# A change to a kernel

A Trainium2 kernel in Tile for eight cores. Each change is traced through the code before it is run; then its result is given, and at the end why.

## The reference

~~~python
import numpy as np
import jax
import jax.numpy as jnp
def _softmax(x, axis=-1):
    return jax.nn.softmax(x, axis=axis)
def _gelu(x):
    return jax.nn.gelu(x, approximate=True)
def _silu(x):
    return jax.nn.silu(x)
def _sigmoid(x):
    return jax.nn.sigmoid(x)
def _layernorm(x, axis=-1, eps=1e-05):
    m = jnp.mean(x, axis=axis, keepdims=True)
    v = jnp.var(x, axis=axis, keepdims=True)
    return (x - m) / jnp.sqrt(v + eps)
def _scatter_add(tgt, idx, src, axis=0):
    return tgt.at[idx].add(src)
def _segment_sum(src, seg, n):
    return jax.ops.segment_sum(src, seg, n)
kernel_name = 'mk_rec_standalone_d1_rec_r8_7e6605'
def setup_float32(seed: int=0):
    np.random.seed(seed)
    _w = jnp.asarray
    def _rec_inputs():
        import jax
        import jax.numpy as jnp
        _rk = jax.random.key(0)
        r_emb_inputs = 7.22013e-05 + 1.00017 * jax.random.normal(jax.random.fold_in(_rk, 1), (2048, 16, 256), jnp.float32)
        return r_emb_inputs
    r_emb_inputs = _rec_inputs()
    def _L0_rec_setup():
        import jax, jax.numpy as jnp
        import numpy as np
        NUM_FIELDS = 16
        EMBED = 256
        BATCH = 256
        NUM_PAIRS = NUM_FIELDS * (NUM_FIELDS - 1) // 2
        key = jax.random.key(0)
        k1, k2, k3 = jax.random.split(key, 3)
        emb_inputs = jax.random.normal(k1, (BATCH, NUM_FIELDS, EMBED), dtype=jnp.float32)
        bound = 1.0 / np.sqrt(NUM_PAIRS)
        weight = jax.random.uniform(k2, (NUM_PAIRS, EMBED, EMBED), dtype=jnp.float32, minval=-bound, maxval=bound)
        bias = jax.random.uniform(k3, (NUM_PAIRS, EMBED), dtype=jnp.float32, minval=-bound, maxval=bound)
        return {'emb_inputs': emb_inputs, 'weight': weight, 'bias': bias}
    _L0_rec_all = _L0_rec_setup()
    _L0_rec_in = {k: v for k, v in _L0_rec_all.items() if k in ('weight', 'bias')}
    del _L0_rec_all
    return {'r_emb_inputs': r_emb_inputs, 'L0_rec_weight': _L0_rec_in['weight'], 'L0_rec_bias': _L0_rec_in['bias']}
def reference_float32(r_emb_inputs, L0_rec_weight, L0_rec_bias):
    import jax
    import jax.numpy as jnp
    def _L0_rec_ref(emb_inputs, weight, bias):
        import jax, jax.numpy as jnp
        import numpy as np
        NUM_FIELDS = 16
        EMBED = 256
        BATCH = 256
        NUM_PAIRS = NUM_FIELDS * (NUM_FIELDS - 1) // 2
        row_idx, col_idx = np.triu_indices(NUM_FIELDS, k=1)
        p = emb_inputs[:, row_idx]
        q = emb_inputs[:, col_idx]
        out = jnp.einsum('bpe,pef->bpf', p, weight) * q + bias
        return out
    y = _L0_rec_ref(r_emb_inputs, L0_rec_weight, L0_rec_bias)
    return y
_drawn_inputs = setup_float32
def setup_float32(seed=0):
    import zlib
    import numpy as np
    out = dict(_drawn_inputs(seed))
    spreads = {}
    factors = {}
    for name, (base, spread) in spreads.items():
        noise = np.random.default_rng([zlib.crc32(name.encode()), seed]).standard_normal(out[name].shape)
        drawn = base * np.exp(spread * noise) if base else spread * noise
        out[name] = jnp.asarray(drawn.astype(out[name].dtype))
    for name, factor in factors.items():
        out[name] = (out[name] * factor).astype(out[name].dtype)
    return out
def setup_inputs():
    return {k: jnp.asarray(v).astype(jnp.bfloat16) for k, v in setup_float32(0).items()}
def reference(**inputs):
    out = reference_float32(**{k: v.astype(jnp.float32) for k, v in inputs.items()})
    return jax.tree.map(lambda v: v.astype(jnp.bfloat16), out)
~~~

## The kernel

This version passes the check below.

~~~python
from concourse import mybir
from concourse.libnrt import (
    PhysicalAddress,
    get_dma_mask_from_physical,
    logical_to_physical_core_id,
)
from concourse.masks import make_identity
F, E, P = 16, 256, 128
PAIRS = [(i, j) for i in range(F) for j in range(i + 1, F)]
NP = len(PAIRS)
BT = 2
CH = 4
ROUNDS = [(0, 2), (2, 2)] + [(p, CH) for p in range(4, NP, CH)]
NR = len(ROUNDS)
NS = 3
NW = 8
AHEAD = 6
NL = 3
BF = mybir.dt.bfloat16
F32 = mybir.dt.float32
MUL, ADD = mybir.AluOpType.mult, mybir.AluOpType.add
NARM = 256
def input_shard_spec():
    return {"r_emb_inputs": (("core_a", "core_b", "hbm"), None, None)}
def segments(p0, n):
    out = []
    for p in range(p0, p0 + n, 2):
        (i0, j0), (i1, j1) = PAIRS[p], PAIRS[p + 1]
        out.append((p, [(0, 2, i0, j0)] if i0 == i1 else [(0, 1, i0, j0), (1, 1, i1, j1)]))
    return out
def blocks(ap):
    return ap.rearrange("p (b n e) -> p b n e", b=BT, e=E)
def kernel(tc, ins, outs):
    nc = tc.nc
    x, w, bias = ins["r_emb_inputs"], ins["L0_rec_weight"], ins["L0_rec_bias"]
    out = outs[0]
    POOL, SP = mybir.EngineType.Pool, mybir.EngineType.SP
    with (
        tc.sbuf_pool(name="const", bufs=1) as const,
        tc.sbuf_pool(name="res", bufs=4) as rpool,
        tc.sbuf_pool(name="tmp", bufs=4) as tpool,
        tc.psum_pool(name="ps", bufs=4) as ps,
        tc.psum_pool(name="psb", bufs=2) as psb,
        tc.psum_pool(name="pst", bufs=2) as pst,
    ):
        bias_sb = const.tile([NP, E], BF, name="bias_sb")
        cuts = [0, 3, 9, F]
        xs = [
            [const.tile([P, f1 - f0, E], BF, name=f"x{b}_{f0}") for f0, f1 in zip(cuts, cuts[1:])]
            for b in range(BT)
        ]
        xT = const.tile([P, F - 1, 2, BT * P], BF, name="xT")
        slots = [
            [const.tile([P, BT * CH * E], BF, name=f"slot{p}_{s}") for s in range(NS)]
            for p in range(1, 8)
        ]
        w0 = const.tile([P, ROUNDS[0][1], 2, E], BF, name="w0")
        wt = [const.tile([P, CH * 2 * E], BF, name=f"wt{k}") for k in range(NW)]
        ident = const.tile([P, P], BF, name="ident")
        def field(b, j, n=1):
            s = max(k for k in range(3) if cuts[k] <= j)
            n = min(n, cuts[s + 1] - j)
            return xs[b][s][:, j - cuts[s] : j - cuts[s] + n], n
        def wview(c):
            if c == 0:
                return w0[:]
            n = ROUNDS[c][1]
            return wt[(c - 1) % NW][:, : n * 2 * E].rearrange("p (n k f) -> p n k f", k=2, f=E)
        def wflat(c):
            return wt[(c - 1) % NW][:, : ROUNDS[c][1] * 2 * E]
        def load_x(eng, b, s):
            eng.dma_start(out=xs[b][s][:], in_=x[b * P : (b + 1) * P, cuts[s] : cuts[s + 1]])
        def load_w(eng, c):
            p0, n = ROUNDS[c]
            eng.dma_start(out=wview(c), in_=w[p0 : p0 + n].rearrange("n (p k) f -> p n k f", k=2))
        make_identity(nc, ident[:])
        done_T = set()
        def transpose_field(i):
            if i in done_T:
                return
            done_T.add(i)
            pt = pst.tile([P, 2, BT * P], BF, name="pt")
            for b in range(BT):
                v = field(b, i)[0][:, 0].rearrange("p (e k) -> p k e", k=2)
                for k in range(2):
                    nc.tensor.transpose(pt[:, k, b * P : (b + 1) * P], v[:, k], ident[:])
            nc.scalar.copy(xT[:, i], pt[:])
        def compute(c, res):
            p0, n = ROUNDS[c]
            wv = wview(c)
            for p, segs in segments(p0, n):
                for _, _, i, _ in segs:
                    transpose_field(i)
                r = p - p0
                bp = psb.tile([P, 2, E], F32, name="bp")
                for h in range(2):
                    nc.tensor.matmul(
                        bp[:, h],
                        lhsT=ident[:NP, p + h : p + h + 1].broadcast_to([NP, P]),
                        rhs=bias_sb[:],
                        start=True,
                        stop=True,
                    )
                bb = tpool.tile([P, 2, E], BF, name="bb")
                nc.scalar.copy(bb[:], bp[:])
                for b in range(BT):
                    acc = ps.tile([P, 2, E], F32, name="acc")
                    for o, m, i, j in segs:
                        for k in range(2):
                            nc.tensor.matmul(
                                acc[:, o : o + m],
                                lhsT=xT[:, i, k, b * P : (b + 1) * P],
                                rhs=wv[:, r + o : r + o + m, k],
                                start=k == 0,
                                stop=k == 1,
                            )
                    t = tpool.tile([P, 2, E], BF, name="t")
                    for o, m, i, j in segs:
                        while m:
                            q, d = field(b, j, m)
                            nc.vector.tensor_tensor(t[:, o : o + d], acc[:, o : o + d], q, MUL)
                            o, m, j = o + d, m - d, j + d
                    nc.vector.tensor_tensor(res[:, b, r : r + 2], t[:], bb[:], ADD)
        with tc.collective(
            replica_groups=[list(range(8))],
            shared_outs=[t[:] for s in slots for t in s] + [t[:] for t in wt],
            sems=7 * NS + NW + NS + NL,
        ) as cc:
            rsem = [cc.sems[r * NS : (r + 1) * NS] for r in range(7)]
            wsem = cc.sems[7 * NS : 7 * NS + NW]
            credit, lsem = cc.sems[7 * NS + NW : -NL], cc.sems[-NL:]
            def announce_w(c):
                cc.wait_inc(wsem[(c - 1) % NW], 16, acquire=[wflat(c)])
            load_x(nc.sync, 0, 0)
            load_x(nc.scalar, 1, 0)
            load_w(nc.sync, 0)
            nc.scalar.dma_start(out=bias_sb[:], in_=bias[:, :])
            load_x(nc.sync, 0, 1)
            load_x(nc.scalar, 1, 1)
            for arm in tc.SwitchCoreId([POOL, SP], n=NARM):
                for c in range(1, AHEAD):
                    if arm.logical % 8 == 0:
                        announce_w(c)
                    else:
                        load_w(nc.sync, c)
            load_x(nc.sync, 0, 2)
            load_x(nc.scalar, 1, 2)
            sent = {}
            for c, (p0, n) in enumerate(ROUNDS):
                size = BT * n * E
                full = rpool.tile([P, BT * CH * E], BF, name="res")
                res = full[:, :size]
                compute(c, blocks(res))
                s = c % NS
                for a, arm in enumerate(tc.SwitchCoreId([POOL, SP], n=NARM)):
                    lg = arm.logical
                    rank, first = lg % 8, lg - lg % 8
                    def target(r):
                        dst = logical_to_physical_core_id(first + r, arm.node_id_4, trn_type="TRN2")
                        pa = PhysicalAddress.from_phys(dst)
                        return pa, get_dma_mask_from_physical(arm.pa.phys, dst)
                    def note(inc, buf=None):
                        entry = sent.setdefault((a, c), [0, []])
                        entry[0] += inc
                        if buf is not None:
                            entry[1].append(buf)
                    def drained(k):
                        inc, held = sent.pop((a, k), (0, []))
                        if inc:
                            cc.wait_inc(lsem[k % NL], inc, acquire_for_writing=held, block_collective=True)
                    def send(r, dst, src, sem):
                        pa, mask = target(r)
                        cc.remote_dma(
                            dst,
                            src,
                            remote_sem=sem,
                            local_sem=lsem[c % NL],
                            pid=pa.pnc,
                            routing_id=pa.rid,
                            dma_engine_mask=mask,
                        )
                        note(mask.bit_count(), src)
                    def signal(r, sem, release):
                        pa, mask = target(r)
                        cc.remote_sem_update(
                            sem,
                            local_sem=lsem[c % NL],
                            pid=pa.pnc,
                            routing_id=pa.rid,
                            dma_engine_mask=mask & -mask,
                            release=release,
                        )
                        note(1)
                    if rank == 0:
                        if c + AHEAD < NR:
                            announce_w(c + AHEAD)
                        order = range(8) if c < 2 else [*range(1, 8), 0]
                        for r in order:
                            src = res if r == 0 else slots[r - 1][s][:, :size]
                            if r:
                                cc.wait_inc(rsem[r - 1][s], 16 if r < 4 else 8, acquire=[src])
                            row = r * BT * P
                            nc.sync.dma_start(
                                out=out[row : row + BT * P, p0 : p0 + n, :].rearrange(
                                    "(b p) n e -> p b n e", p=P
                                ),
                                in_=blocks(src),
                            )
                        drained(c - 2)
                        if c + NS < NR:
                            for r in range(1, 8):
                                rel = [slots[r - 1][s][:, :size]]
                                if r == 1 and c:
                                    rel.append(wflat(c))
                                signal(r, credit[s], rel)
                    else:
                        if c + AHEAD < NR:
                            load_w(nc.sync, c + AHEAD)
                        dst = slots[rank - 1][s][:, :size]
                        if c >= NS:
                            cc.wait_inc(
                                credit[s], 1, acquire_for_writing=[slots[rank - 1][s][:]], block_collective=True
                            )
                        drained(c - 2)
                        send(0, dst, res, rsem[rank - 1][s])
                        if rank == 1:
                            for k in {0: [1, 2, 3], 1: [4, 5, 6]}.get(c, [c + 5]):
                                if k < NR:
                                    send(0, wflat(k), wflat(k), wsem[(k - 1) % NW])
                    if c == NR - 1:
                        drained(c - 1)
                        drained(c)
~~~

## The check

Each version is built for the chip and then run in the instruction-level simulator with its race detector on. The run must end, and the outputs must be finite and agree with the reference within bounds. A version can fail by a data race, a semaphore race, a deadlock, NaN or inf, wrong values, a read of memory that it has not written, or a refusal by the build. The simulator fills memory that was never written with NaN and refuses most reads of bytes that still belong to an earlier tile. Tile gives a tile its slot at its first write; tiles of one tag take their slots in the order in which the code first writes them, while other ready work may be reordered; a deadlock over slots is found when the kernel is built.

## Change 1, to the kernel above

~~~diff
--- before.py
+++ after.py
@@ -14,12 +14,17 @@
 NR = len(ROUNDS)
 NS = 3
 NW = 8
-AHEAD = 6
+GROUPS = [[0, 1]] + [[c] for c in range(2, NR)]
+NOWN = 2
+LOADS = {0: [3, 4], 1: [5, 6], 2: [7, 8]}
+PUSHES = {0: [2], 1: [3, 4], 2: [5, 6], 3: [7, 8]}
+EARLY = 8
 NL = 3
 BF = mybir.dt.bfloat16
 F32 = mybir.dt.float32
 MUL, ADD = mybir.AluOpType.mult, mybir.AluOpType.add
 NARM = 256
+NWARM = 5
 def input_shard_spec():
     return {"r_emb_inputs": (("core_a", "core_b", "hbm"), None, None)}
 def segments(p0, n):
@@ -54,7 +59,9 @@
             [const.tile([P, BT * CH * E], BF, name=f"slot{p}_{s}") for s in range(NS)]
             for p in range(1, 8)
         ]
-        w0 = const.tile([P, ROUNDS[0][1], 2, E], BF, name="w0")
+        w01 = [const.tile([P, ROUNDS[c][1], 2, E], BF, name=f"w_{c}") for c in range(NOWN)]
+        gate = const.tile([P, 8], BF, name="gate")
+        warm = const.tile([P, 512], BF, name="warm")
         wt = [const.tile([P, CH * 2 * E], BF, name=f"wt{k}") for k in range(NW)]
         ident = const.tile([P, P], BF, name="ident")
         def field(b, j, n=1):
@@ -62,29 +69,43 @@
             n = min(n, cuts[s + 1] - j)
             return xs[b][s][:, j - cuts[s] : j - cuts[s] + n], n
         def wview(c):
-            if c == 0:
-                return w0[:]
+            if c < NOWN:
+                return w01[c][:]
             n = ROUNDS[c][1]
-            return wt[(c - 1) % NW][:, : n * 2 * E].rearrange("p (n k f) -> p n k f", k=2, f=E)
+            return wt[(c - NOWN) % NW][:, : n * 2 * E].rearrange("p (n k f) -> p n k f", k=2, f=E)
         def wflat(c):
-            return wt[(c - 1) % NW][:, : ROUNDS[c][1] * 2 * E]
+            return wt[(c - NOWN) % NW][:, : ROUNDS[c][1] * 2 * E]
         def load_x(eng, b, s):
             eng.dma_start(out=xs[b][s][:], in_=x[b * P : (b + 1) * P, cuts[s] : cuts[s + 1]])
         def load_w(eng, c):
             p0, n = ROUNDS[c]
             eng.dma_start(out=wview(c), in_=w[p0 : p0 + n].rearrange("n (p k) f -> p n k f", k=2))
+        nc.vector.memset(warm[:], 0.0)
         make_identity(nc, ident[:])
+        wp = ps.tile([P, 2, E], F32, name="acc")
+        for _ in range(NWARM):
+            nc.tensor.matmul(
+                wp[:].rearrange("p n e -> p (n e)"), lhsT=warm[:, :P], rhs=warm[:], start=True, stop=True
+            )
         done_T = set()
         def transpose_field(i):
             if i in done_T:
                 return
             done_T.add(i)
-            pt = pst.tile([P, 2, BT * P], BF, name="pt")
+            if i:
+                pt = pst.tile([P, 2, BT * P], BF, name="pt")
             for b in range(BT):
+                if not i:
+                    pt = pst.tile([P, 2, BT * P], BF, name="pt")
+                cols = slice(b * P, (b + 1) * P)
                 v = field(b, i)[0][:, 0].rearrange("p (e k) -> p k e", k=2)
                 for k in range(2):
-                    nc.tensor.transpose(pt[:, k, b * P : (b + 1) * P], v[:, k], ident[:])
-            nc.scalar.copy(xT[:, i], pt[:])
+                    nc.tensor.transpose(pt[:, k, cols], v[:, k], ident[:])
+                if not i:
+                    copy = nc.scalar.copy if b else nc.vector.tensor_copy
+                    copy(xT[:, i, :, cols], pt[:, :, cols])
+            if i:
+                nc.scalar.copy(xT[:, i], pt[:])
         def compute(c, res):
             p0, n = ROUNDS[c]
             wv = wview(c)
@@ -130,37 +151,42 @@
             wsem = cc.sems[7 * NS : 7 * NS + NW]
             credit, lsem = cc.sems[7 * NS + NW : -NL], cc.sems[-NL:]
             def announce_w(c):
-                cc.wait_inc(wsem[(c - 1) % NW], 16, acquire=[wflat(c)])
+                cc.wait_inc(wsem[(c - NOWN) % NW], 16, acquire=[wflat(c)])
             load_x(nc.sync, 0, 0)
-            load_x(nc.scalar, 1, 0)
-            load_w(nc.sync, 0)
+            load_w(nc.scalar, 0)
+            load_x(nc.sync, 1, 0)
             nc.scalar.dma_start(out=bias_sb[:], in_=bias[:, :])
+            nc.scalar.copy(gate[:, :4], warm[:, :4])
+            load_w(nc.sync, 1)
             load_x(nc.sync, 0, 1)
-            load_x(nc.scalar, 1, 1)
+            load_x(nc.sync, 1, 1)
             for arm in tc.SwitchCoreId([POOL, SP], n=NARM):
-                for c in range(1, AHEAD):
-                    if arm.logical % 8 == 0:
+                if arm.logical % 8 == 0:
+                    for c in range(NOWN, EARLY + 1):
                         announce_w(c)
-                    else:
-                        load_w(nc.sync, c)
-            load_x(nc.sync, 0, 2)
-            load_x(nc.scalar, 1, 2)
+                else:
+                    load_w(nc.sync, NOWN)
             sent = {}
-            for c, (p0, n) in enumerate(ROUNDS):
-                size = BT * n * E
-                full = rpool.tile([P, BT * CH * E], BF, name="res")
-                res = full[:, :size]
-                compute(c, blocks(res))
-                s = c % NS
+            for g, group in enumerate(GROUPS):
+                res = {}
+                for c in group:
+                    full = rpool.tile([P, BT * CH * E], BF, name="res")
+                    res[c] = full[:, : BT * ROUNDS[c][1] * E]
+                    compute(c, blocks(res[c]))
+                    if c == 0:
+                        for b in range(BT):
+                            nc.vector.memset(xs[b][2][:, 0, :1], 0.0)
+                            load_x(nc.scalar, b, 2)
                 for a, arm in enumerate(tc.SwitchCoreId([POOL, SP], n=NARM)):
                     lg = arm.logical
                     rank, first = lg % 8, lg - lg % 8
+                    sem = lsem[g % NL]
                     def target(r):
                         dst = logical_to_physical_core_id(first + r, arm.node_id_4, trn_type="TRN2")
                         pa = PhysicalAddress.from_phys(dst)
                         return pa, get_dma_mask_from_physical(arm.pa.phys, dst)
                     def note(inc, buf=None):
-                        entry = sent.setdefault((a, c), [0, []])
+                        entry = sent.setdefault((a, g), [0, []])
                         entry[0] += inc
                         if buf is not None:
                             entry[1].append(buf)
@@ -168,65 +194,86 @@
                         inc, held = sent.pop((a, k), (0, []))
                         if inc:
                             cc.wait_inc(lsem[k % NL], inc, acquire_for_writing=held, block_collective=True)
-                    def send(r, dst, src, sem):
+                    def send(r, dst, src, rsem):
                         pa, mask = target(r)
                         cc.remote_dma(
                             dst,
                             src,
-                            remote_sem=sem,
-                            local_sem=lsem[c % NL],
+                            remote_sem=rsem,
+                            local_sem=sem,
                             pid=pa.pnc,
                             routing_id=pa.rid,
                             dma_engine_mask=mask,
                         )
                         note(mask.bit_count(), src)
-                    def signal(r, sem, release):
+                    def signal(r, rsem, release):
                         pa, mask = target(r)
                         cc.remote_sem_update(
-                            sem,
-                            local_sem=lsem[c % NL],
+                            rsem,
+                            local_sem=sem,
                             pid=pa.pnc,
                             routing_id=pa.rid,
                             dma_engine_mask=mask & -mask,
                             release=release,
                         )
                         note(1)
-                    if rank == 0:
-                        if c + AHEAD < NR:
-                            announce_w(c + AHEAD)
-                        order = range(8) if c < 2 else [*range(1, 8), 0]
-                        for r in order:
-                            src = res if r == 0 else slots[r - 1][s][:, :size]
-                            if r:
-                                cc.wait_inc(rsem[r - 1][s], 16 if r < 4 else 8, acquire=[src])
-                            row = r * BT * P
+                    def land(r, c):
+                        return slots[r - 1][c % NS][:, : BT * ROUNDS[c][1] * E]
+                    def store(r, c, src):
+                        p0, n = ROUNDS[c]
+                        row = r * BT * P
+                        for b0, b1 in [(0, 1), (1, 2)] if c == r == 0 else [(0, BT)]:
                             nc.sync.dma_start(
-                                out=out[row : row + BT * P, p0 : p0 + n, :].rearrange(
+                                out=out[row + b0 * P : row + b1 * P, p0 : p0 + n, :].rearrange(
                                     "(b p) n e -> p b n e", p=P
                                 ),
-                                in_=blocks(src),
+                                in_=blocks(src)[:, b0:b1],
                             )
-                        drained(c - 2)
-                        if c + NS < NR:
+                    loads = LOADS.get(g, [g + 1 + 6])
+                    if rank == 0:
+                        if g not in LOADS:
+                            for k in loads:
+                                if k < NR:
+                                    announce_w(k)
+                        if g == 0:
+                            for c in group:
+                                store(0, c, res[c])
+                        for c in group:
                             for r in range(1, 8):
-                                rel = [slots[r - 1][s][:, :size]]
-                                if r == 1 and c:
-                                    rel.append(wflat(c))
-                                signal(r, credit[s], rel)
+                                src = land(r, c)
+                                cc.wait_inc(rsem[r - 1][c % NS], 16 if r < 4 else 8, acquire=[src])
+                                store(r, c, src)
+                            if g:
+                                store(0, c, res[c])
+                        drained(g - 2)
+                        for c in group:
+                            if c + NS < NR:
+                                for r in range(1, 8):
+                                    rel = [land(r, c)]
+                                    if r == 1 and c >= NOWN:
+                                        rel.append(wflat(c))
+                                    signal(r, credit[c % NS], rel)
                     else:
-                        if c + AHEAD < NR:
-                            load_w(nc.sync, c + AHEAD)
-                        dst = slots[rank - 1][s][:, :size]
-                        if c >= NS:
-                            cc.wait_inc(
-                                credit[s], 1, acquire_for_writing=[slots[rank - 1][s][:]], block_collective=True
-                            )
-                        drained(c - 2)
-                        send(0, dst, res, rsem[rank - 1][s])
+                        if g in LOADS:
+                            c = group[0]
+                            nc.sync.dma_start(out=gate[:, 4:8], in_=res[c][:, :4])
+                        for k in loads:
+                            if k < NR:
+                                load_w(nc.sync, k)
+                        drained(g - 2)
+                        for c in group:
+                            if c >= NS:
+                                cc.wait_inc(
+                                    credit[c % NS],
+                                    1,
+                                    acquire_for_writing=[slots[rank - 1][c % NS][:]],
+                                    block_collective=True,
+                                )
+                            send(0, land(rank, c), res[c], rsem[rank - 1][c % NS])
                         if rank == 1:
-                            for k in {0: [1, 2, 3], 1: [4, 5, 6]}.get(c, [c + 5]):
+                            for k in PUSHES.get(g, [g + 1 + 5]):
                                 if k < NR:
-                                    send(0, wflat(k), wflat(k), wsem[(k - 1) % NW])
-                    if c == NR - 1:
-                        drained(c - 1)
-                        drained(c)
+                                    send(0, wflat(k), wflat(k), wsem[(k - NOWN) % NW])
+                    if g == len(GROUPS) - 1:
+                        drained(g - 1)
+                        drained(g)
~~~

### Trace

1. Hunks in order.
 - Constants: `AHEAD` goes; `GROUPS`, `NOWN = 2`, `LOADS`, `PUSHES`, `EARLY = 8`, `NWARM` arrive.
 - Tiles: `w0` becomes `w01[0..1]`; `gate` (16 B per partition) and `warm` (1 KiB) are new.
 - `wview`/`wflat` index `wt[(c - 2) % 8]`.
 - Warm-up: a memset and five matmuls into a PSUM tile of tag `acc`.
 - `transpose_field(0)` uses one `pt` per batch half, copied by VectorE or ScalarE.
 - Prologue: loads reordered, a gate copy added, early announces of rounds 2..8 on rank 0 and one early load elsewhere.
 - Main loop: by group; rounds 0 and 1 share an arm; `load_x(.., b, 2)` follows round 0 behind a memset.
 - Arms: `lsem[g % NL]`, `land`, `store`, and the tables for loads and pushes.

2. Sizes. `NP` = 120, so `NR` = 2 + 29 = 31 and `GROUPS` has 30 entries; for g >= 1 the round is c = g + 1. SBUF growth is w_1 (2·2·256·2 = 2048 B), 16 B and 1024 B: small. PSUM: `ps` has 4 banks ([2,256] fp32 = 2 KiB), `psb` 2 and `pst` 2 (2·256·2 B = 1 KiB, padded to a bank); 8 banks, unchanged.

3. Warm-up. Is `warm` written before it is read? `nc.vector.memset(warm[:], 0.0)` precedes the matmuls and the gate copy. The output is 512 fp32 columns, one bank, with `start=True`. `wp` takes the first `acc` slot and has no reader; its release depends on its matmuls only. The bf16 operands are legal. Closed.

4. `transpose_field(0)`. Each half writes `pt[:, k, cols]` and copies exactly `pt[:, :, cols]`. Two slots carry the two halves, so the VectorE and ScalarE reads are in different banks. Unwritten columns of `pt` are not read. The output rows are 128 bf16, even and contiguous, as the Trainium skill's PSUM page asks of 2-byte transposes. Closed.

5. `load_x(.., 2)` after round 0. Fields 9..15 are first needed as q by round 3 (pairs 8..11 are (0,9)..(0,12)). The memset writes one element of `xs[b][2]` and the load overwrites the whole tile, a tracked write after write. Rounds 0 and 1 use fields 0..4. Closed.

6. Gate. `gate[:, :4]` comes from `warm`; `gate[:, 4:8]` comes from `res[c][:, :4]` by DMA after compute. Nothing reads it. Legal.

7. Group 0 slots and credits. Rounds 0 and 1 land in slots 0 and 1, round 2 in slot 2; the first credit waits are at c = 3 (credit[0]) and c = 4 (credit[1]). Rank 0 signals both in its g = 0 arm. `lsem[g % 3]` is drained at g + 2 before reuse at g + 3, and the last group drains g - 1 and g. `res` has 4 slots and group 0 takes two. Closed.

8. Reuse of `wt` across cores. Rank 1 pushes c + 5 in round c >= 5, into the slot of round c - 3. The credit wait of round c is met by rank 0's signal of round c - 3, which releases `wflat(c - 3)`. For g = 4: c = 5, push 10 into `wt[0]`, round 2's slot, after credit from round 2. Closed.

9. Do the tables cover every round? Loads: early 2; g = 0 gives 3, 4; g = 1 gives 5, 6; g = 2 gives 7, 8; g = 3 uses `[g + 1 + 6]` = 10. Pushes: 2; 3, 4; 5, 6; 7, 8; then g = 4 gives `[g + 1 + 5]` = 10. Announces: 2..8 early, then g = 3 gives 10. Round 9 is in none of them. Its view is `wt[(9 - 2) % 8]` = `wt[7]`, whose first writer is round 17, loaded at g = 10. `compute(9, ..)` runs at g = 8 and reads `wt[7]` with nothing having filled it, on every core. If a run reaches round 9, it multiplies unwritten bytes, NaN in the simulator. The former formulas had no gap: loads 1..5 then c + 6 from 6, pushes 1..6 then c + 5 from 7.

10. Does a run reach round 9? Early arm of rank 0: `for c in range(NOWN, EARLY + 1): announce_w(c)`, each `cc.wait_inc(wsem[(c - NOWN) % NW], 16, acquire=[wflat(c)])`, inside `SwitchCoreId([POOL, SP])`, ahead of the g = 0 arm. Who increments?
 - c = 2: rank 1 at g = 0. c = 3, 4: rank 1 at g = 1 (round 2). Neither needs a credit.
 - c = 5, 6: rank 1 at g = 2 (round 3), after `cc.wait_inc(credit[c % NS], 1, .., block_collective=True)` on credit[0].
 - c = 7, 8: rank 1 at g = 3 (round 4), after credit[1].

11. Who gives credit[0]? Rank 0, with `signal(r, credit[c % NS], rel)` in its g = 0 arm, after the stores of the landed slots, since `rel` holds `land(r, c)`. That arm comes after the early arm on the same two engines.
 - If the waits stand on Pool, they precede rank 0's remote signals there.
 - If they stand on SP, they precede `nc.sync.dma_start(out=out[..])`, and the release of the slot cannot come before the store that reads it.
 Either way, rank 0 waits on `wsem[3]` (round 5) while rank 1, before its push of round 5, waits on credit[0], which rank 0 has not sent.

12. Would the earlier arrangement have met the same cycle? It announced 1..5 early, and rank 1 pushed those in rounds 0 and 1, before any credit wait. Later, `announce_w(c + 6)` in round c was met by a push in round c + 1, whose credit came from round c - 2, already signalled. So the old order is free of the cycle even with blocking waits; the new one moves announces for rounds 5..8 ahead of the credits they depend on.

13. Could the wait be passive? `block_collective=True` is absent from `announce_w`, so the wait might hold only users of `wflat(c)` rather than the remote queue. The printed lines do not show how it is lowered; the switch names only Pool and SP as engines that can carry it, and step 11 covers both as in-order queues. If it were deferred to readers, step 9 would be the failure instead.

14. How far do the others get? Ranks 2..7 also stop at credit[0] in round 3; `res` has four buffers, so with no drain, compute stops a few rounds later, before round 9. The hang therefore precedes the unwritten read.

15. Weighing. The tables' hole at round 9 is certain once reached, so a pass is nearly excluded. The credit cycle between rank 0's early waits and rank 1's round 3 is met earlier, if the announce waits hold their queue. The forecast is a hang first, with NaN from `wt[7]` as the alternative.

Verdict before the run: it deadlocks (chance of passing: 3 in 100).

### Result

The version read memory that it had not written, or went out of bounds.

~~~text
concourse.bass_interp.WorkerFailure: Worker process crashed during simulation: 2 (exit code 1)
Worker 2 raised RuntimeError: Attempt to read data for sbuf tensor wt7_152 (id: 46) accessed memory that's uninitialized
~~~

## Trying a fix

Step 9 found this fault. The uninitialized tensor `wt7_152` in the message is `wt[7]`, the buffer of round 9, which no load, push or announce covers. Worker 2 is likely the core with rank 1. The repair must add round 9 to all three schedules.

~~~diff
--- before.py
+++ after.py
@@ -17,7 +17,7 @@
 GROUPS = [[0, 1]] + [[c] for c in range(2, NR)]
 NOWN = 2
-LOADS = {0: [3, 4], 1: [5, 6], 2: [7, 8]}
-PUSHES = {0: [2], 1: [3, 4], 2: [5, 6], 3: [7, 8]}
-EARLY = 8
+LOADS = {0: [3, 4], 1: [5, 6], 2: [7, 8, 9]}
+PUSHES = {0: [2], 1: [3, 4], 2: [5, 6], 3: [7, 8, 9]}
+EARLY = 9
 NL = 3
 BF = mybir.dt.bfloat16
~~~

Round 9 is the first user of `wt[7]`, so its load at g = 2, push at g = 3 and early announce need no credit. Round 17 follows round 9's credit. The early waits only declare counts, so they hold no engine. Group 3 now makes four transfers on `lsem[0]`, as round 0 did before the change. The remaining risk is a race or wrong values that the unwritten read hid in the later rounds; the recounted schedules show none. Chance of passing: 88 in 100.

The patched version passed the check.

The run confirms that round 9 now arrives and that nothing else in the simulated kernel fails; the patched version was not run on a chip. The patch cures the fault and gives up no part of the change: it adds one load to group 2, one push to group 3 and one early announce on rank 0. By the code the push could also stand in group 4, as `4: [9, 10]` in `PUSHES` (not run). No run tested the three table edits apart.

## Why change 1 failed

A matmul may read a buffer only after a write, here a load or an arrival, has filled it; that refusal is the checker's rule. Before the change, fallbacks that joined their starting lists without a gap protected every round. All three schedules must be mended together: an announce on rank 0 without rank 1's push would declare a count that never comes.

A chip would be harmed, by the code alone: round 9's matmuls would take whatever bytes its buffer held, giving wrong outputs for four pairs (not run).

The trace in hindsight. Step 9 found the real cause, with the right round and slot, but step 15 ranked it second. Step 10's list of which group pushes which round is true. The first wrong step is 11: it treated `cc.wait_inc(wsem[(c - NOWN) % NW], 16, acquire=[wflat(c)])` as an instruction that holds Pool or SP. By default such a call only declares a coming count; this core's later accesses of `wflat(c)` wait for it. Rank 0's credits for rounds 0 and 1 therefore do not stand behind the announces of rounds 5 to 8, and there is no cycle. The patched version keeps those early announces and passes.

Step 13 raised exactly this and set it aside. The printed code marks the difference: `block_collective=True` stands on the credit and drain waits and is absent from `announce_w`. Step 14, which has the other ranks stop before round 9, falls with step 11: a worker reached the unwritten read.

Step 12 holds in its arithmetic, though the cycle it guards against does not exist.

To carry over. When a schedule is split into a table plus a fallback formula, list every round on each side of the seam for load, announce and push. A `cc.wait_inc` on a slot of `cc.sems` without `block_collective=True` holds no engine by itself; this core's later users of its `acquire=` buffers wait for the count, so while the kernel runs it can close a cycle through an access of those buffers. The end of the kernel also waits for every announced count, so a count that never comes still hangs there.
